# A change to a kernel

A Trainium2 kernel in raw Bass. Each change is traced through the code before it is run; then its result is given, and at the end why.

## The inputs

From the reference program:

~~~python
kernel_name = 'mk_adaln_d1_jaxref_r4_66d669'
~~~

The reference program's inputs, by name, type and shape:

~~~text
L0_attn_hidden_states: float32 [16, 512, 256]
L0_attn_Wq: float32 [256, 256]
L0_attn_bq: float32 [256]
L0_attn_Wk: float32 [256, 256]
L0_attn_bk: float32 [256]
L0_attn_Wv: float32 [256, 256]
L0_attn_bv: float32 [256]
L0_attn_dist_emb: float32 [511, 16]
L0_attn_Wo: float32 [256, 256]
L0_attn_bo: float32 [256]
L0_attn_ln_gamma: float32 [256]
L0_attn_ln_beta: float32 [256]
L0_ffn_w_router: float32 [8, 256]
L0_ffn_b_router: float32 [8]
L0_ffn_w_experts: float32 [8, 256, 256]
L0_ffn_b_experts: float32 [8, 256]
L0_c: float32 [16, 256]
L0_wmod: float32 [256, 1536]
~~~

## The kernel

This version passes the check below. Parts that the changes do not touch are left out, as marked.

~~~python
from contextlib import ExitStack
import concourse.bass as bass
from concourse import mybir
F32 = mybir.dt.float32
BF16 = mybir.dt.bfloat16
U32 = mybir.dt.uint32
ALU = mybir.AluOpType
ACT = mybir.ActivationFunctionType
P = 128
NB, S, E = 16, 512, 256
H = 16
D = E // H
M = 256
KC = E // P
TT = S // P
NE = 8
EPS_LN = 1e-5
EPS_ATTN = 1e-12
A_PARTS = (0, 1, 2, 0, 1, 0)
B_PARTS = (0, 0, 0, 1, 1, 2)
ROWS = len(A_PARTS) * D
D_B_PARTS = (0, 0, 1, 1, 2, 0)
LOADED = ((0, 0, 2 * D), (5 * D, 2 * D, D))
COPIED = ((2 * D, 0, 2 * D), (4 * D, 0, D))
SD = 3 * D
LOADS = 16 * len(LOADED)
GB = P // H
EARLY = 12
NG = NB // GB
CW = 64
NC = S // CW
TB = 128
NT = S // TB
TAB = 2 * S
# ... lines 35 to 37 left out
QW = TB // NQ
SA, CA1, GAG, GAB, SB, CB1, GB_ = range(7)
NMOD = 7
def later(engine, semaphore, value):
    if isinstance(value, int) and value <= 0:
        return
    engine.wait_ge(semaphore, value)
def rows_of(parts):
    runs, at = [], 0
    while at < len(parts):
        n = 1
        while at + n < len(parts) and parts[at + n] == parts[at] + n:
            n += 1
        runs.append((at * D, parts[at] * D, n * D))
        at += n
    return runs
A_RUNS, B_RUNS = rows_of(A_PARTS), rows_of(B_PARTS)
T_PAIR = 2 * D
T_Q_LOADED, T_Q_COPY = ((0, 0, T_PAIR), (4 * D, 2 * D, D), (5 * D, 0, D)), T_PAIR
T_K_LOADED, T_K_COPY = ((0, 0, T_PAIR), (2 * D, 2 * D, D), (3 * D, 0, D)), 2 * T_PAIR
def modulation(nc, ins, mod_d, tab_d):
    ctx = ExitStack()
    with ctx:
        def sb(name, shape, dt=F32):
            return ctx.enter_context(nc.sbuf_tensor(name, shape, dt))
        def sem(name):
            return ctx.enter_context(nc.semaphore(name))
        cT = sb("m_cT", [P, KC, NB])
        en = sb("m_en", [P, KC, NB])
        den = sb("m_den", [P, KC, NB])
        rec = sb("m_rec", [P, KC, NB])
        act = sb("m_silu", [P, KC, NB])
        wmod = sb("m_wmod", [P, KC, 6 * E])
        gamma = sb("m_gamma", [NB, E])
        beta = sb("m_beta", [NB, E])
        up = sb("m_up", [NB, 2, E])
        dn = sb("m_dn", [NB, 2, E])
# ... lines 75 to 82 left out
        parts = sb("m_parts", [D, 3, TAB], BF16)
# ... lines 84 to 89 left out
        step = sem("m_step")
# ... lines 91 to 93 left out
        stored = sem("m_stored")
        with nc.Block() as block:
            @block.sync
            def _(sp):
                sp.dma_start(cT[:], ins["cT"].rearrange("(k p) b -> p k b", p=P)).then_inc(loaded, 16)
                sp.dma_start(eT[:, 0:2 * M - 1], ins["eT"]).then_inc(e_loaded, 16)
                sp.dma_start(wmod[:], ins["wmod"].rearrange("(k p) n -> p k n", p=P)).then_inc(loaded, 16)
                sp.dma_start(gamma[:], ins["gamma"].partition_broadcast(NB)).then_inc(loaded, 16)
                sp.dma_start(beta[:], ins["beta"].partition_broadcast(NB)).then_inc(loaded, 16)
                sp.wait_ge(table_done, 1)
                for row, part in enumerate(D_B_PARTS):
                    sp.dma_start(tab_d[row * D:(row + 1) * D, :], parts[:, part, :]).then_inc(stored, 16)
                sp.wait_ge(mod_done, 1)
                sp.dma_start(mod_d[:, :, :], mod[:]).then_inc(stored, 16)
                sp.wait_ge(stored, 16 * (len(D_B_PARTS) + 1))
            @block.scalar
            def _(act_e):
                act_e.wait_ge(loaded, 64)
                nc.scalar.activation(en[:], cT[:], ACT.Exp, scale=-1.0).then_inc(exp_done, 1)
            @block.tensor
            def _(pe):
# ... lines 115 to 121 left out
            def _(dve):
                done = [0, 0]
                def then(instruction):
                    done[0] += 1
                    instruction.then_inc(step, 1)
# ... lines 127 to 167 left out
def projections(nc, ins, mod_d, tab_d, h_d, n_d, rows_d, v_d, nat, n_stored, early, nb=NB):
    tab, k_early, tab_loaded, k_loaded, k_copied = early
    ctx = ExitStack()
    with ctx:
        def sb(name, shape, dt=F32):
            return ctx.enter_context(nc.sbuf_tensor(name, shape, dt))
        def ps(name, shape, dt=F32):
            return ctx.enter_context(nc.psum_tensor(name, shape, dt))
        def sem(name):
            return ctx.enter_context(nc.semaphore(name))
# ... lines 178 to 181 left out
        ident = sb("a_ident", [P, P])
# ... lines 183 to 189 left out
        inv = sb("a_inv", [P, 2, TT])
# ... lines 191 to 195 left out
        part = sb("a_part", [P, 2, 2, 3, KC, S], BF16)
# ... lines 197 to 212 left out
        step = sem("a_step")
# ... lines 214 to 228 left out
        def n_out(m):
            pair, s = divmod(m, 3)
# ... lines 231 to 236 left out
        with nc.Block() as block:
            @block.sync
            def _(sp):
                for i, name in enumerate(("wq", "wk")):
                    sp.dma_start(wqk[:, i], ins[name].rearrange("(k p) n -> p k n", p=P)).then_inc(w_loaded, 16)
                    sp.dma_start(bqk[:, i], ins["b" + name[1]]).then_inc(w_loaded, 16)
                sp.dma_start(wv[:], ins["wv"].rearrange("(k p) n -> p k n", p=P)).then_inc(w_loaded, 16)
                sp.dma_start(bv[:], ins["bv"].partition_broadcast(P)).then_inc(w_loaded, 16)
                def store_nat(g, i):
                    to = n_d[i][g].rearrange("r (p t) n -> p r (t n)", t=TT)
                    for s in range(3):
                        out, value = n_out(6 * (GB * g + GB - 1) + 3 * i + s)
                        sp.wait_ge(out, value)
                        sp.dma_start(to[:, s * D:(s + 1) * D, :],
                                     nat[:, i, s * D:(s + 1) * D].rearrange("p r t n -> p r (t n)")
                                     ).then_inc(n_stored[i][s], 16)
                def load_early():
                    sp.dma_start(tab[:], tab_d[:, :]).then_inc(tab_loaded, 16)
                    for s in range(3):
                        sp.wait_ge(n_stored[1][s], 16)
# ... lines 257 to 261 left out
                def store_rows(b, i):
# ... lines 263 to 265 left out
                    to = rows_d[i][b].rearrange("(c r) h w -> c (r h) w", c=3 * KC).rearrange("c p w -> p c w")
                    sp.dma_start(to, part[:, u, i].rearrange("p s c w -> p (s c) w")).then_inc(rows_stored[u][i], 16)
                for b in range(nb):
# ... lines 269 to 273 left out
                    if b and b % GB == 0:
                        store_nat(b // GB - 1, 1)
                    sp.wait_ge(vs_done, b + 1)
                    sp.dma_start(v_d[b], vs[:, u].rearrange("p h t d -> p (h t d)")).then_inc(v_stored[u], 16)
# ... lines 278 to 288 stand in the diff
                    for i in range(2):
                        sp.wait_ge(rows_stored[u][i], 16 * (nb // 2))
            @block.gpsimd
            def _(pool):
                def load(b):
                    u = b % 2
                    later(pool, h_done, b - 1)
                    pool.dma_start(x[:, u], x_v[b]).then_inc(x_loaded[u], 16)
                    pool.dma_start(md[:, u], mod_d[b, SA:CA1 + 1, :].partition_broadcast(P)).then_inc(x_loaded[u], 16)
                load(0)
                load(1)
                nc.gpsimd.memset(ident[:], 0.0).then_inc(ident_zero, 1)
                pool.wait_ge(ident_zero, 1)
                nc.gpsimd.affine_select(out=ident[:], in_=ident[:], compare_op=ALU.not_equal, fill=1.0,
                                        base=0, pattern=[[-1, P]], channel_multiplier=1).then_inc(ident_step, 1)
                pool.wait_ge(ident_step, 1)
                nc.gpsimd.tensor_copy(identb[:], ident[:]).then_inc(ident_done, 1)
                for b in range(nb):
# ... lines 307 to 310 left out
                    nc.gpsimd.tensor_tensor(h[:, u], xn[:, u], md[:, u, 1:2, :].to_broadcast([P, TT, E]),
                                            ALU.mult).then_inc(h_step, 1)
# ... lines 313 to 326 left out
            def _(pe):
# ... lines 328 to 357 left out
                def turn_part(b, i, s):
# ... lines 359 to 364 left out
                    for t in range(TT):
                        for c in range(KC):
                            src = part[:, u, i, s, c, :].rearrange("p (m t) -> p t m", t=TT)[:, t, :]
# ... lines 368 to 391 left out
            def _(act):
# ... lines 393 to 414 left out
                def empty_parts(b, i, s):
# ... lines 416 to 418 left out
                    to, src = nat_of(b, m)
# ... lines 420 to 441 left out
            def _(dve):
# ... lines 443 to 497 left out
                def empty_parts(b, i):
# ... lines 499 to 501 left out
                    to, src = nat_of(b, m)
# ... lines 503 to 520 left out
def distances(nc, n_d, r_d, nat, n_stored, early, ng=NG):
    tab, k_early, tab_loaded, k_loaded, k_copied = early
    ctx = ExitStack()
    with ctx:
        def sb(name, shape, dt=F32):
            return ctx.enter_context(nc.sbuf_tensor(name, shape, dt))
        def sem(name):
            return ctx.enter_context(nc.semaphore(name))
        UNIT = 1024
        QL = UNIT // TB
# ... lines 531 to 535 left out
        COPIES = len(COPIED)
# ... lines 537 to 562 left out
        with nc.Block() as block:
            @block.gpsimd
            def _(pool):
# ... lines 566 to 590 left out
            def _(pe):
# ... lines 592 to 601 left out
                def k_unit(i, n):
# ... lines 603 to 606 left out
                    for a in range(KR):
                        c = n * KR + a
                        at = base(i) + TB - 1 - c
# ... lines 610 to 622 left out
            def _(act):
                def load(x, source, loaded):
                    for row, first, rows in LOADED:
                        act.dma_start(x[row:row + rows].rearrange("r l n -> r (l n)"),
                                      source[first:first + rows].rearrange("r l n -> r (l n)")).then_inc(loaded, 16)
                def load_q(i, c):
                    g, rc, lc = tiles[i]
                    at = lc * TB + c * QW
                    later(act, q_units, NU * (i - 1) + UQ * (c + 1))
                    for s in range(3):
                        act.wait_ge(n_stored[0][s], 16 * (g + 1))
                    load(q[c], n_d[0][g, :, at:at + QW, :], q_loaded[c])
                def load_k(i, c):
                    g, rc, lc = tiles[i]
                    at = rc * TB + c * QW
                    later(act, k_units, NU * (i - 1) + UQ * (c + 1))
                    for s in range(3):
                        act.wait_ge(n_stored[1][s], 16 * (g + 1))
                    load(k[c], n_d[1][g, :, at:at + QW, :], k_loaded[c])
                def fill(i, n):
                    act.wait_ge(k_units, NU * i + n + 1)
                    if n == 0:
                        if i == 1:
                            for part in range(2):
                                for s in range(3):
                                    act.wait_ge(n_stored[part][s], 16 * NG)
# ... lines 649 to 654 left out
                for i in range(NTILE):
                    for n in range(NU):
                        fill(i, n)
                        if i == 0 and n % 2 == 1 and n // 2 in range(3, NQ + 2):
                            if n == 7:
                                for s in range(3):
                                    act.wait_ge(n_stored[0][s], 16 * NG)
# ... lines 662 to 667 left out
            def _(dve):
                for i in range(NTILE):
                    dve.wait_ge(k_out, NU * (i + 1))
                    for n in range(NU):
                        dve.wait_ge(q_units, NU * i + n + 1)
                        part = r[i % 2][:, n * QL:(n + 1) * QL, :]
                        nc.vector.tensor_tensor(part, pq[n % 2][:], part, ALU.add).then_inc(q_added, 1)
            @block.sync
# ... lines 676 to 681 stand in the diff
                        at = lc * TB * TB + p * PART * TB
                        sp.dma_start(r_d[g][rc, :, at:at + PART * TB],
                                     r[i % 2][:, p * PART:(p + 1) * PART, :].rearrange("n l r -> n (l r)")
# ... lines 685 to 691 stand in the diff
            return ctx.enter_context(nc.sbuf_tensor(name, shape, dt))
        def ps(name, shape):
            return ctx.enter_context(nc.psum_tensor(name, shape, F32))
        def sem(name):
            return ctx.enter_context(nc.semaphore(name))
        GH = 4
        CT = P // GH
        U = 2 * GH
        RR = 6
        RING = 2
        SLOTS = 2 * H
        NH, NGR = nb * H, nb * H // GH
        BG = H // GH
        GT = GH * TT
        ident = sb("t_ident", [P, P])
        qa = sb("t_qa", [ROWS, 1, SLOTS, S], BF16)
        kb = sb("t_kb", [ROWS, 1, SLOTS, S], BF16)
        vv = sb("t_v", [P, 2, GH, TT, D])
        vx = sb("t_vx", [P, 2, GH, TT, 2, D])
        r = sb("t_r", [P, RR, NT, TT, TB])
        neg = sb("t_neg", [P, RING, TT, S])
        low = sb("t_low", [P, RING, TT])
# ... lines 714 to 732 stand in the diff
        HEAD = 16 * NT
        scored = sem("t_scored")
        added = sem("t_added")
        pool_sub = sem("t_pool_sub")
        act_sub = sem("t_act_sub")
        turned = sem("t_turned")
# ... lines 739 to 751 stand in the diff
                    step_of(step, j)
            for step in range(2, NH // U):
                for j in range(U):
                    step_of(step, j)
            for j in range(heads_after):
                step_of(NH // U, j)
        with nc.Block() as block:
            @block.gpsimd
            def _(pool):
                nc.gpsimd.memset(vx[:], 1.0).then_inc(ident_zero, 1)
                nc.gpsimd.memset(ident[:], 0.0).then_inc(ident_zero, 1)
                pool.wait_ge(ident_zero, 2)
                nc.gpsimd.affine_select(out=ident[:], in_=ident[:], compare_op=ALU.not_equal, fill=1.0,
                                        base=0, pattern=[[-1, P]], channel_multiplier=1).then_inc(ident_done, 1)
                def subtract(n, j, t):
                    pool.wait_ge(added, TT * n + t + 1)
                    nc.gpsimd.tensor_scalar(neg[:, j % RING, t, :], neg[:, j % RING, t, :],
                                            low[:, j % RING, t:t + 1], None, ALU.subtract).then_inc(pool_sub, 1)
                def copy_v(step, k):
                    G = 2 * step + k
# ... lines 772 to 812 stand in the diff
                    later(sp, added, TT * (n - RR + 1))
                    for c in range(NT):
                        src = r_d[g][c, n - g * P, 0:NT * TB * TB].rearrange("(p x) -> p x", x=TT * TB)
                        sp.dma_start(r[:, n % RR, c].rearrange("p t r -> p (t r)"), src).then_inc(r_loaded[n % RR], 16)
                def load_v(b, k):
                    G = BG * b + k
                    later(sp, v_copied, G - 1)
                    sp.dma_start(vv[:, k % 2].rearrange("p h t d -> p (h t d)"),
# ... lines 821 to 832 stand in the diff
                        load_r(g, H * b + j, j)
# ... lines 834 to 841 stand in the diff
                        batch(g, first, u)
                    for pair in range(first + 1, last):
                        for u in range(2):
# ... lines 845 to 852 stand in the diff
            def _(pe):
                pe.wait_ge(ident_done, 1)
                def score(n, j, t):
                    later(pe, added, TT * n + t - 1)
                    lhs = qa[:, 0, n % SLOTS, :].rearrange("r (p t) -> r t p", t=TT)[:, t, :]
                    nc.tensor.matmul(p_s[t % 2][:], lhs, kb[:, :, n % SLOTS, :],
                                     start=True, stop=True).then_inc(scored, 1)
                def turn(n, j, t):
                    if t < 2:
                        pe.wait_ge(pool_sub, 2 * n + t + 1)
# ... lines 863 to 866 left out
                    for c in range(TT):
                        last = nc.tensor.transpose(p_t[t // 2][:, t % 2, c, :],
                                                   neg[:, j % RING, t, c * P:(c + 1) * P], ident[:])
                    last.then_inc(turned, 1)
                def weigh(G, par, c):
                    if c == 0:
                        pe.wait_ge(exped, 2 * GH * (G + 1))
                        pe.wait_ge(v_copied, G + 1)
                        later(pe, emptied, G)
                    for j in range(GH):
                        last = nc.tensor.matmul(p_c[j * CT:(j + 1) * CT, :],
                                                vx[:, par, j, c].rearrange("p o d -> p (o d)"),
# ... lines 879 to 896 stand in the diff
                    for t in range(TT):
                        k = TT * j + t
                        nxt = n + (t + 1) // TT
                        if not fixed or nxt < NH:
                            score(nxt, j + (t + 1) // TT, (t + 1) % TT)
                        if not fixed or 1 <= n <= NH:
                            turn(n - 1, j - 1, t)
                        G = 2 * step + k // GT - 1
# ... lines 905 to 922 stand in the diff
                    batch(b)
                batch(nb - 1, last=True)
                for j in range(GH + 3):
                    head(NH // U, j)
            @block.vector
            def _(dve):
                def add(n, j, t, step):
                    dve.wait_ge(scored, TT * n + t + 1)
# ... lines 931 to 934 left out
                    nc.vector.tensor_tensor_reduce(out=neg[:, j % RING, t, :].rearrange("p (c r) -> p c r", r=TB),
                                                   in0=p_s[t % 2][:].rearrange("p (c r) -> p c r", r=TB),
# ... lines 937 to 949 stand in the diff
                    for t in range(TT):
# ... lines 951 to 961 stand in the diff
                def subtract(n, j, t):
                    act.wait_ge(added, TT * n + t + 1)
                    nc.scalar.activation(neg[:, j % RING, t, :], neg[:, j % RING, t, :], ACT.Identity,
                                         bias=low[:, j % RING, t:t + 1], scale=-1.0).then_inc(act_sub, 1)
                def exp(n, j, half, G):
                    act.wait_ge(turned, TT * n + 2 * half + 2)
                    if j % GH == 0 and half == 0:
                        later(act, weighed, TT * (G - 1))
                    to = eT[:, j // GH % 2, j % GH, :, 2 * half:2 * half + 2, :].rearrange("p c t q -> p t c q")
                    nc.scalar.activation(to, p_t[half][:], ACT.Exp, scale=(1.0 if half else -1.0)).then_inc(exped, 1)
                def empty(G):
                    act.wait_ge(weighed, TT * (G + 1))
                    later(act, ctx_stored[G % CS], STORE * (G // CS))
                    nc.scalar.activation(cs[:, G % CS, :], p_c[:], ACT.Copy).then_inc(emptied, 1)
                def head(step, j):
                    n = U * step + j
                    fixed = isinstance(n, int)
                    if not fixed or n < NH:
                        subtract(n, j, 2)
                    if not fixed or 1 <= n <= NH:
                        exp(n - 1, (j - 1) % U, 1, 2 * step + (j - 1) // GH)
                    if not fixed or n < NH:
                        subtract(n, j, 3)
# ... lines 985 to 1014 stand in the diff
            return ctx.enter_context(nc.sbuf_tensor(name, shape, dt))
        def ps(name, shape):
            return ctx.enter_context(nc.psum_tensor(name, shape, F32))
        def sem(name):
            return ctx.enter_context(nc.semaphore(name))
        EP = NE // 2
        NV = EP - 1
        SEG = 32
        BR = 3 * SEG
        ident = sb("e_ident", [P, P])
# ... lines 1025 to 1030 left out
        be = sb("e_be", [BR, E])
# ... lines 1032 to 1035 left out
        h = sb("e_h", [P, 2, TT, E])
        x = sb("e_x", [P, 2, TT, E])
# ... lines 1038 to 1043 stand in the diff
        st = sb("e_stats", [P, TT, 6])
        mv = sb("e_mv", [P, TT, 2])
        var = sb("e_var", [P, TT])
        root = sb("e_root", [P, TT])
        inv = sb("e_inv", [P, TT])
# ... lines 1049 to 1052 left out
        h2T = sb("e_h2T", [P, 2, KC, S])
        lg = sb("e_logits", [P, TT, NE])
        best = sb("e_best", [P, TT, NE])
        at = sb("e_at", [P, TT, NE], U32)
        atf = sb("e_atf", [P, TT, NE])
        first = sb("e_first", [P, TT, NE])
# ... lines 1059 to 1068 left out
        pX = [ps(f"e_pX{i}", [P, 2, E]) for i in range(EP)]
        pR = pT[:, 0, 0:TT * NE].rearrange("p (t e) -> p t e", t=TT)
        pM = pT[0:BR, 1, 0:S // 2].bitcast(BF16).rearrange("e (t p) -> e t p", t=TT)
# ... lines 1072 to 1079 left out
        wo_loaded = sem("e_wo_loaded")
        bo_loaded = sem("e_bo_loaded")
# ... lines 1082 to 1087 stand in the diff
        sums_done = sem("e_sums_done")
        a_done = sem("e_a_done")
        step = sem("e_step")
# ... lines 1091 to 1112 left out
        x_v = ins["x"].rearrange("b (p t) e -> b p t e", t=TT)
        h_v = h_d.rearrange("b (p t) e -> b p t e", t=TT)
        out_v = out.rearrange("b (p t) e -> b p t e", t=TT)
        with nc.Block() as block:
            @block.sync
            def _(sp):
                def load(b):
# ... lines 1120 to 1125 stand in the diff
                    later(sp, h2_done, b - 1)
                    sp.dma_start(md[:, u], mod_d[b, GAG:CB1 + 1, :].partition_broadcast(P)).then_inc(in_loaded[u], 16)
                sp.dma_start(wo[:], ins["wo"].rearrange("(k p) n -> p k n", p=P)).then_inc(wo_loaded, 16)
                sp.dma_start(bo[:], ins["bo"].partition_broadcast(P)).then_inc(bo_loaded, 16)
                load(0)
                sp.dma_start(wr[:], ins["wr"].rearrange("(k p) n -> p k n", p=P)).then_inc(w_loaded, 16)
                sp.dma_start(br[:], ins["br"].partition_broadcast(P)).then_inc(w_loaded, 16)
                sp.wait_ge(be_zero, 1)
                for s in range(3):
                    sp.dma_start(be[s * SEG:s * SEG + NE, :], ins["be"]).then_inc(be_loaded, 16)
# ... lines 1136 to 1143 stand in the diff
                nc.gpsimd.memset(be[:], 0.0).then_inc(be_zero, 1)
                nc.gpsimd.memset(mask3[:], 0.0).then_inc(mask_zero, 1)
                pool.wait_ge(ident_zero, 1)
                nc.gpsimd.affine_select(out=ident[:], in_=ident[:], compare_op=ALU.not_equal, fill=1.0,
                                        base=0, pattern=[[-1, P]], channel_multiplier=1).then_inc(ident_step, 1)
                pool.wait_ge(ident_step, 1)
                nc.gpsimd.tensor_copy(identb[:], ident[:]).then_inc(ident_done, 1)
                pool.wait_ge(bo_loaded, 16)
                def sums(b):
                    u = b % 2
                    pool.wait_ge(in_loaded[u], 48 * (b // 2 + 1))
                    later(pool, a_done, b - 1)
                    later(pool, x1_done, b - 1)
                    for t in range(TT):
                        last = nc.gpsimd.tensor_tensor(hb[:, u, t, :], h[:, u, t, :], bo[:], ALU.add)
                    last.then_inc(sums_done, 1)
# ... lines 1160 to 1165 stand in the diff
                    pool.wait_ge(odd_step, (NV - 1) * (tile + 1))
                    pool.wait_ge(last_two_done, tile + 1)
# ... lines 1168 to 1176 left out
                    nc.gpsimd.tensor_tensor(y[:, u, t, :], y[:, u, t, :], gb[:, u, :], ALU.mult).then_inc(y_step, 1)
                    pool.wait_ge(y_step, NY * (tile + 1))
                    nc.gpsimd.tensor_tensor(y[:, u, t, :], y[:, u, t, :], x1[:, u, t, :], ALU.add).then_inc(y_done, 1)
                def store(b):
                    u = b % 2
                    pool.wait_ge(y_done, TT * (b + 1))
                    pool.dma_start(out_v[b], y[:, u]).then_inc(y_stored[u], 16)
                    if b + 2 < nb:
# ... lines 1185 to 1196 stand in the diff
                for u in range(2):
                    pool.wait_ge(y_stored[u], 16 * (nb // 2))
            @block.tensor
            def _(pe):
                pe.wait_ge(ident_done, 1)
# ... lines 1202 to 1208 stand in the diff
                            last = nc.tensor.matmul(pA[:, t, :], cT[:, u, k, t * P:(t + 1) * P], wo[:, k, :],
                                                    start=(k == 0), stop=(k == KC - 1))
                    last.then_inc(attn_done, 1)
                def turn_h2(b):
                    pe.wait_ge(h2_done, b + 1)
                    later(pe, mT_out, b)
                    for t in range(TT):
                        for c in range(KC):
                            last = nc.tensor.transpose(pT[:, c, t * P:(t + 1) * P], h2[:, t, c * P:(c + 1) * P], ident[:])
# ... lines 1218 to 1276 left out
            def _(act):
# ... lines 1278 to 1291 left out
                def take_first_odd(b, t):
# ... lines 1293 to 1296 left out
                    nc.scalar.activation(odd[:, u, t, :], pX[0][:, 1, :], ACT.Copy,
                                         scale=mask[:, u, t, 1:2]).then_inc(odd_first, 1)
                def take_last_two(b, t):
                    u = b % 2
                    act.wait_ge(x_unit, EP * (TT * b + t + 1))
                    for i in range(2):
                        last = nc.scalar.activation(last_two[:, u, t, i, :], pX[EP - 1][:, i, :], ACT.Copy,
                                                    scale=mask[:, u, t, NE - 2 + i:NE - 1 + i])
# ... lines 1305 to 1327 left out
            def _(dve):
# ... lines 1329 to 1332 left out
                def split_biases():
# ... lines 1334 to 1342 left out
                    for s in range(3):
                        rows = slice(s * SEG, (s + 1) * SEG)
# ... lines 1345 to 1411 left out
                def combine(b, t, first=0, last_n=NV):
# ... lines 1413 to 1415 left out
                    for n in range(first, last_n):
# ... lines 1417 to 1422 left out
                        nc.vector.scalar_tensor_tensor(even[:, u, t, :], pX[n][:, 0, :], m[:, 2 * n:2 * n + 1],
                                                       even[:, u, t, :], ALU.mult, ALU.add).then_inc(even_step, 1)
                        if n:
                            if n > 1:
                                dve.wait_ge(odd_step, (NV - 1) * tile + n - 1)
                            nc.vector.scalar_tensor_tensor(odd[:, u, t, :], pX[n][:, 1, :], m[:, 2 * n + 1:2 * n + 2],
# ... lines 1429 to 1434 stand in the diff
                split_biases()
                for b in range(nb):
# ... lines 1437 to 1448 left out
def program(nc, ins, out):
    def scratch(name, shape, dt=F32):
        return nc.dram_tensor(name, shape, dt, kind="Internal").ap()
    mod_d = scratch("mod_scratch", [NB, NMOD, E])
    tab_d = scratch("table_scratch", [ROWS, TAB], BF16)
    h_d = scratch("h_scratch", [NB, S, E])
    v_d = scratch("v_scratch", [NB, P, H, TT, D])
# ... lines 1456 to 1461 stand in the diff
        nat = ctx.enter_context(nc.sbuf_tensor("ad_nat", [P, 2, SD, TT, P], BF16))[:]
        tab = ctx.enter_context(nc.sbuf_tensor("ad_tab", [ROWS, TAB], BF16))
        k_early = ctx.enter_context(nc.sbuf_tensor("ad_k", [ROWS, 2, QW, P], BF16))[:]
        def sem(name):
            return ctx.enter_context(nc.semaphore(name))
        n_stored = [[sem(f"ad_n_stored{i}_{s}") for s in range(3)] for i in range(2)]
        tab_loaded = sem("ad_tab_loaded")
        k_loaded = [sem(f"ad_k_loaded{c}") for c in range(NQ)]
        k_copied = [sem(f"ad_k_copied{c}") for c in range(NQ)]
# ... lines 1471 to 1478 stand in the diff
    from concourse.bass_utils import run_bass_kernel_spmd
    a = {n: np.asarray(v) for n, v in inputs.items()}
    def attn(name):
        return a["L0_attn_" + name]
    def by_d(w):
        return w.reshape(-1, H, D).transpose(0, 2, 1).reshape(-1, E)
    arrays = {
        "x": attn("hidden_states"), "cT": a["L0_c"].T, "wmod": a["L0_wmod"], "eT": attn("dist_emb").T,
# ... lines 1487 to 1494 left out
    maps, ins = {}, {}
    for name, array in arrays.items():
        array = np.ascontiguousarray(array)
        maps["in_" + name] = array
        ins[name] = nc.dram_tensor("in_" + name, array.shape, mybir.dt.from_np(array.dtype), kind="ExternalInput").ap()
# ... lines 1500 to 1502 left out
~~~

## The check

Each version is built for the chip and then run in the instruction-level simulator with its race detector on. The run must end, and the outputs must be finite and agree with the reference within bounds. A version can fail by a data race, a semaphore race, a deadlock, NaN or inf, wrong values, a read of memory that it has not written, or a refusal by the build. The simulator fills memory that was never written with NaN and refuses most reads of bytes that still belong to an earlier tile. The race detector takes semaphore waits and drains, with what follows from them, as order. Queue order serves between TensorE's matmuls and transposes, except in the row-tile case below; on another engine it does not order a compute instruction's write after an earlier compute instruction's read, whatever the distance. It also counts as data races, when nothing orders them, two engines on one PSUM bank and 32-partition quadrant, reads included; two matmuls from different row tiles of one tiling mode into one bank and quadrant; and two Pool instructions in which different Q7 cores both read or both write the same 16 partitions, the cores being counted from each operand's start partition. A wait on an engine's compute instruction covers its earlier compute instructions. Most reads of SBUF or PSUM bytes last written under another tensor's name are refused, padding included.

## Change 1, to the kernel above

~~~diff
--- before.py
+++ after.py
@@ -278,11 +278,10 @@
                     store_rows(b, 0)
                     if b == nb - 1:
                         store_rows(b, 1)
-                    if b % GB == GB - 1:
-                        store_nat(b // GB, 0)
+                    if b == GB - 1:
+                        store_nat(0, 0)
                     if b == EARLY:
                         load_early()
-                store_nat(NG - 1, 1)
                 for u in range(2):
                     sp.wait_ge(h_stored[u], 16 * (nb // 2))
                     sp.wait_ge(v_stored[u], 16 * (nb // 2))
@@ -676,6 +675,12 @@
             def _(sp):
                 UP = NU // NP
                 PART = TB // NP
+                for x in range(2):
+                    to = n_d[x][NG - 1].rearrange("r (p t) n -> p r (t n)", t=TT)
+                    for s in range(3):
+                        sp.dma_start(to[:, s * D:(s + 1) * D, :],
+                                     nat[:, x, s * D:(s + 1) * D].rearrange("p r t n -> p r (t n)")
+                                     ).then_inc(n_stored[x][s], 16)
                 for i, (g, rc, lc) in enumerate(tiles):
                     for p in range(NP):
                         sp.wait_ge(q_added, NU * i + UP * (p + 1))
@@ -685,7 +690,7 @@
                                      ).then_inc(r_stored[i % 2], 16)
                 for u in range(2):
                     sp.wait_ge(r_stored[u], 16 * NP * NTILE // 2)
-def attention(nc, rows_d, v_d, r_d, cT_d, nb=NB):
+def attention(nc, rows_d, v_d, r_d, cT_d, sums_d, inv_d, nb=NB):
     ctx = ExitStack()
     with ctx:
         def sb(name, shape, dt=F32):
@@ -714,19 +719,18 @@
         eT = sb("t_eT", [P, 2, GH, TT, TT, P])
         CS = 3
         cs = sb("t_cs", [P, CS, S])
-        inv = sb("t_inv", [P, TT, GH])
-        wide = sb("t_wide", [P, GT, CT])
+        sums = sb("t_sums", [P, H * S // P])
+        inv = sb("t_inv", [P, H * S // P])
         tiny = sb("t_tiny", [P, 8])
         p_s = [ps(f"t_ps{i}", [P, S]) for i in range(2)]
         p_t = [ps(f"t_pt{i}", [P, 2, TT, P]) for i in range(2)]
         p_c = ps("t_pc", [P, S])
-        p_i = ps("t_pi", [P, S])
         ident_zero = sem("t_ident_zero")
         ident_done = sem("t_ident_done")
-        batch_loaded = sem("t_batch_loaded")
-        BATCH = 16 * (len(T_Q_LOADED) + len(T_K_LOADED))
-        COPIES = (10, 11, 12, 14)
-        batch_copied = sem("t_batch_copied")
+        batch_loaded = [sem(f"t_batch_loaded{i}") for i in range(2)]
+        NPAIR = len(A_PARTS)
+        HALF = 16 * 2 * NPAIR
+        AHEAD = 6
         v_loaded = [sem(f"t_v_loaded{i}") for i in range(2)]
         v_copied = sem("t_v_copied")
         r_loaded = [sem(f"t_r_loaded{i}") for i in range(RR)]
@@ -739,13 +743,19 @@
         exped = sem("t_exped")
         weighed = sem("t_weighed")
         emptied = sem("t_emptied")
-        summed = sem("t_summed")
+        sums_loaded = sem("t_sums_loaded")
         inverted = sem("t_inverted")
-        widened = sem("t_widened")
-        spread = sem("t_spread")
-        scaled = sem("t_scaled")
+        inv_stored = sem("t_inv_stored")
         ctx_stored = [sem(f"t_ctx_stored{i}") for i in range(CS)]
-        STORE = 16 * GH
+        STORE = 16 * (GH + 1)
+        LAG = 3
+        def load_rows(engine, b, half, pair, x):
+            tensor, parts = ((qa, A_PARTS), (kb, B_PARTS))[x]
+            first = H // 2 * half
+            at = b % 2 * H + first
+            engine.dma_start(tensor[pair:ROWS:NPAIR, 0, at:at + H // 2, :].rearrange("d h w -> d (h w)"),
+                             rows_d[x][b, parts[pair] * D:(parts[pair] + 1) * D, first:first + H // 2
+                                       ].rearrange("d h w -> d (h w)")).then_inc(batch_loaded[half], 16)
         def rounds(engine, step_of, heads_after):
             for step in range(2):
                 for j in range(U):
@@ -772,41 +782,17 @@
                     pool.wait_ge(v_loaded[k], 16 * (step + 1))
                     later(pool, weighed, TT * (G - 1))
                     nc.gpsimd.tensor_copy(vx[:, k, :, :, 0, :], vv[:, k]).then_inc(v_copied, 1)
-                def widen(G):
-                    pool.wait_ge(inverted, G + 1)
-                    later(pool, spread, G)
-                    nc.gpsimd.tensor_copy(wide[:], inv[:].rearrange("p t j -> p (t j)").unsqueeze(2)
-                                          .to_broadcast([P, GT, CT])).then_inc(widened, 1)
                 def head(step, j):
                     n = U * step + j
                     fixed = isinstance(n, int)
                     if not fixed or n < NH:
                         for t in range(2):
                             subtract(n, j, t)
-                    if j % GH == 1 and (not fixed or 2 * GH <= n):
-                        widen(2 * step + j // GH - 2)
                     if j % GH == 1 and (not fixed or n < NH):
                         copy_v(step, j // GH)
-                def copy_rows(b, i, subtracted):
-                    heads = slice(b % 2 * H + GH * i, b % 2 * H + GH * (i + 1))
-                    pool.wait_ge(batch_loaded, BATCH * (b + 1))
-                    later(pool, pool_sub, subtracted)
-                    nc.gpsimd.tensor_copy(
-                        qa[T_Q_COPY:T_Q_COPY + T_PAIR, 0, heads, :].rearrange("r h w -> r (h w)").bitcast(F32),
-                        qa[0:T_PAIR, 0, heads, :].rearrange("r h w -> r (h w)").bitcast(F32)).then_inc(batch_copied, 1)
-                    pool.wait_ge(batch_copied, 2 * (BG * b + i) + 1)
-                    nc.gpsimd.tensor_copy(
-                        kb[T_K_COPY:T_K_COPY + T_PAIR, :, heads, :].rearrange("r c h w -> r c (h w)").bitcast(F32),
-                        kb[0:T_PAIR, :, heads, :].rearrange("r c h w -> r c (h w)").bitcast(F32)).then_inc(batch_copied, 1)
-                    pool.wait_ge(batch_copied, 2 * (BG * b + i) + 2)
                 pool.wait_ge(ident_done, 1)
-                for i in range(BG):
-                    copy_rows(0, i, 0)
                 for n in range(NH + GH + 2):
                     head(n // U, n % U)
-                    b, j = n // H + 1, n % H
-                    if b < nb and j in COPIES:
-                        copy_rows(b, COPIES.index(j), 2 * (n + 1))
             @block.sync
             def _(sp):
                 def load_r(g, n, j):
@@ -821,12 +807,23 @@
                                  v_d[b, :, k * GH:(k + 1) * GH].rearrange("p h t d -> p (h t d)")
                                  ).then_inc(v_loaded[k % 2], 16)
                 def store(b, k):
-                    sp.wait_ge(scaled, BG * b + k + 1)
                     G = BG * b + k
+                    sp.wait_ge(emptied, G + 1)
                     for j in range(GH):
                         row = (GH * k + j) * D
                         sp.dma_start(cT_d[b, row:row + D, :], cs[j * CT:j * CT + D, G % CS, :]
                                      ).then_inc(ctx_stored[G % CS], 16)
+                    sp.dma_start(sums_d[b, GH * k:GH * (k + 1), :], cs[D:P:CT, G % CS, :]).then_inc(ctx_stored[G % CS], 16)
+                def load_sums(b):
+                    for i in range(CS):
+                        sp.wait_ge(ctx_stored[i], STORE * ((BG * b + BG - 1 - i) // CS + 1))
+                    later(sp, inverted, b)
+                    sp.dma_start(sums[:], sums_d[b].rearrange("h s -> (h s)").rearrange("(p x) -> p x", p=P)
+                                 ).then_inc(sums_loaded, 16)
+                def store_inv(b):
+                    sp.wait_ge(inverted, b + 1)
+                    sp.dma_start(inv_d[b].rearrange("h s -> (h s)").rearrange("(p x) -> p x", p=P), inv[:]
+                                 ).then_inc(inv_stored, 16)
                 def batch(g, pair, u):
                     b = 2 * pair + u
                     for j in range(H):
@@ -834,8 +831,18 @@
                         k = j // GH
                         if j % GH == 0:
                             load_v(b, k)
-                        if j % GH == 1 and BG * b + k >= 4:
-                            store(b + (k - 4) // BG, (k - 4) % BG)
+                        done, step = divmod(H * b + j - AHEAD, H)
+                        if 0 <= done < nb - 1 and step < 2 * NPAIR:
+                            if step == 0:
+                                later(sp, scored, TT * H * done)
+                            for x in range(2):
+                                load_rows(sp, done + 1, step // NPAIR, step % NPAIR, x)
+                        if j % GH == 1 and BG * b + k >= LAG:
+                            store(b + (k - LAG) // BG, (k - LAG) % BG)
+                        if j == 5 and b >= 2:
+                            store_inv(b - 2)
+                        if j == 13 and b >= 1:
+                            load_sums(b - 1)
                 for g in range(NG):
                     first, last = g * GB // 2, (g + 1) * GB // 2 - 1
                     for u in range(2):
@@ -845,8 +852,10 @@
                             batch(g, pair, u)
                     for u in range(2):
                         batch(g, last, u)
-                for k in range(BG - 4, BG):
+                for k in range(BG - LAG, BG):
                     store(nb - 1, k)
+                store_inv(nb - 2)
+                sp.wait_ge(inv_stored, 16 * (nb - 1))
                 for i in range(CS):
                     sp.wait_ge(ctx_stored[i], STORE * ((NGR - 1 - i) // CS + 1))
             @block.tensor
@@ -879,18 +888,6 @@
                                                 eT[:, par, j, c].rearrange("p t q -> p (t q)"),
                                                 start=(c == 0), stop=(c == TT - 1))
                     last.then_inc(weighed, 1)
-                def sums(G):
-                    pe.wait_ge(emptied, G + 1)
-                    later(pe, scaled, G)
-                    for t in range(TT):
-                        last = nc.tensor.transpose(p_i[:, t * P:(t + 1) * P], cs[:, G % CS, t * P:(t + 1) * P], ident[:])
-                    last.then_inc(summed, 1)
-                def widen(G):
-                    pe.wait_ge(widened, G + 1)
-                    for t in range(TT):
-                        last = nc.tensor.transpose(p_i[:, t * P:(t + 1) * P],
-                                                   wide[:, t * GH:(t + 1) * GH, :].rearrange("p j w -> p (j w)"), ident[:])
-                    last.then_inc(spread, 1)
                 def head(step, j):
                     n = U * step + j
                     fixed = isinstance(n, int)
@@ -905,18 +902,13 @@
                         if k % GT in (6, 14) and 0 <= G < NGR:
                             for c in range(2):
                                 weigh(G, (k // GT - 1) % 2, (k % GT - 6) // 4 + c)
-                        G = 2 * step + k // GT - 2
-                        if k % GT == 4 and (not fixed or 0 <= G < NGR):
-                            sums(G)
-                        if k % GT == 9 and (not fixed or 0 <= G < NGR):
-                            widen(G)
-                pe.wait_ge(batch_copied, 2)
+                pe.wait_ge(batch_loaded[0], HALF)
                 score(0, 0, 0)
                 def batch(b, last=False):
                     for s in range(H // U):
                         for j in range(U):
-                            if j % GH == GH - 1 and not (last and s == H // U - 1 and j == U - 1):
-                                pe.wait_ge(batch_copied, 2 * (BG * b + (U * s + j) // GH + 2))
+                            if j == U - 1 and not (last and s == H // U - 1):
+                                pe.wait_ge(batch_loaded[1 - s], HALF * (b + 1 + s))
                             head(H // U * b + s, j)
                 batch(0)
                 for b in range(1, nb - 1):
@@ -937,13 +929,10 @@
                                                    in1=r[:, n % RR, :, t, :], scale=-0.25,
                                                    scalar=3.0e38, op0=ALU.add, op1=ALU.min,
                                                    accum_out=low[:, j % RING, t:t + 1]).then_inc(added, 1)
-                def invert(G):
-                    dve.wait_ge(summed, G + 1)
-                    sums = p_i[:].rearrange("p (t j w) -> p t j w", j=GH, w=CT)[:, :, :, D]
-                    nc.vector.reciprocal(inv[:], sums).then_inc(inverted, 1)
-                def scale(G):
-                    dve.wait_ge(spread, G + 1)
-                    nc.vector.tensor_tensor(cs[:, G % CS, :], cs[:, G % CS, :], p_i[:], ALU.mult).then_inc(scaled, 1)
+                def invert(b):
+                    dve.wait_ge(sums_loaded, 16 * (b + 1))
+                    later(dve, inv_stored, 16 * b)
+                    nc.vector.reciprocal(inv[:], sums[:]).then_inc(inverted, 1)
                 def head(step, j):
                     n = U * step + j
                     fixed = isinstance(n, int)
@@ -951,11 +940,8 @@
                         k = TT * j + t
                         if not fixed or n < NH:
                             add(n, j, t, step)
-                        G = 2 * step + k // GT - 2
-                        if k % GT == 5 and (not fixed or 0 <= G < NGR):
-                            invert(G)
-                        if k % GT == 11 and (not fixed or 0 <= G < NGR):
-                            scale(G)
+                        if t == 3 and n % H == H - 2 and H <= n < NH:
+                            invert(n // H - 1)
                 rounds(dve, head, GH + 3)
             @block.scalar
             def _(act):
@@ -985,30 +971,21 @@
                         exp(n, j, 0, 2 * step + j // GH)
                     if j % GH == GH - 1 and (not fixed or 7 <= n):
                         empty(2 * step + j // GH - 1)
-                pieces = [(qa, rows_d[0], run) for run in T_Q_LOADED] + [(kb, rows_d[1], run) for run in T_K_LOADED]
-                def load(b, piece):
-                    u = b % 2
-                    tensor, src, (row, stored, rows) = pieces[piece]
-                    act.dma_start(tensor[row:row + rows, 0, u * H:(u + 1) * H, :].rearrange("r h w -> r (h w)"),
-                                  src[b, stored:stored + rows].rearrange("r h w -> r (h w)")).then_inc(batch_loaded, 16)
-                def batch(b, last=False):
+                def batch(b):
                     for s in range(H // U):
                         for j in range(U):
                             head(H // U * b + s, j)
-                            for piece in range(len(pieces)):
-                                if 3 * piece // 2 == U * s + j and not last:
-                                    if piece == 0:
-                                        later(act, scored, TT * H * b)
-                                    load(b + 1, piece)
-                for piece in range(len(pieces)):
-                    load(0, piece)
+                for half in range(2):
+                    for pair in range(NPAIR):
+                        for x in range(2):
+                            load_rows(act, 0, half, pair, x)
                 batch(0)
                 for b in range(1, nb - 1):
                     batch(b)
-                batch(nb - 1, last=True)
+                batch(nb - 1)
                 for j in range(GH):
                     head(NH // U, j)
-def experts(nc, ins, mod_d, h_d, cT_d, out, nb=NB):
+def experts(nc, ins, mod_d, h_d, cT_d, sums_d, inv_d, out, nb=NB):
     ctx = ExitStack()
     with ctx:
         def sb(name, shape, dt=F32):
@@ -1038,6 +1015,9 @@
         md = sb("e_mod", [P, 2, 4, E])
         gb = sb("e_gb", [P, 2, E])
         cT = sb("e_cT", [P, 2, KC, S])
+        ib = sb("e_inv_rows", [P, 2, KC, S])
+        last_sums = sb("e_sums", [P, H * S // P])
+        last_inv = sb("e_last_inv", [P, H * S // P])
         hb = sb("e_hb", [P, 2, TT, E])
         xb = sb("e_xb", [P, 2, TT, E])
         a = sb("e_a", [P, TT, E])
@@ -1082,6 +1062,10 @@
         w_loaded = sem("e_w_loaded")
         NW = 16 * 4
         ctx_loaded = [sem(f"e_ctx_loaded{u}") for u in range(2)]
+        sums_loaded = sem("e_sums_loaded")
+        inverted = sem("e_inverted")
+        inv_stored = sem("e_inv_stored")
+        ctx_scaled = sem("e_ctx_scaled")
         in_loaded = [sem(f"e_in_loaded{u}") for u in range(2)]
         gb_loaded = [sem(f"e_gb_loaded{u}") for u in range(2)]
         attn_done = sem("e_attn_done")
@@ -1120,6 +1104,12 @@
                     u = b % 2
                     later(sp, attn_done, b - 1)
                     sp.dma_start(cT[:, u], cT_d[b].rearrange("(k p) l -> p k l", p=P)).then_inc(ctx_loaded[u], 16)
+                    if b == nb - 1:
+                        sp.wait_ge(inv_stored, 16)
+                    for row in range(H):
+                        k, part = divmod(row, P // D)
+                        sp.dma_start(ib[part * D:(part + 1) * D, u, k, :], inv_d[b, row].partition_broadcast(D)
+                                     ).then_inc(ctx_loaded[u], 16)
                     later(sp, sums_done, 2 * (b - 1))
                     sp.dma_start(h[:, u], h_v[b]).then_inc(in_loaded[u], 16)
                     sp.dma_start(x[:, u], x_v[b]).then_inc(in_loaded[u], 16)
@@ -1136,8 +1126,14 @@
                 for k in range(KC):
                     sp.dma_start(we[:, k, :], ins["we"][k * P:(k + 1) * P, :]).then_inc(w_loaded, 16)
                 load(1)
+                sp.dma_start(last_sums[:], sums_d[nb - 1].rearrange("h s -> (h s)").rearrange("(p x) -> p x", p=P)
+                             ).then_inc(sums_loaded, 16)
                 for b in range(2, nb):
                     load(b)
+                    if b == 2:
+                        sp.wait_ge(inverted, 1)
+                        sp.dma_start(inv_d[nb - 1].rearrange("h s -> (h s)").rearrange("(p x) -> p x", p=P), last_inv[:]
+                                     ).then_inc(inv_stored, 16)
             @block.gpsimd
             def _(pool):
                 nc.gpsimd.memset(ident[:], 0.0).then_inc(ident_zero, 1)
@@ -1160,6 +1156,10 @@
                     for t in range(TT):
                         last = nc.gpsimd.tensor_tensor(xb[:, u, t, :], x[:, u, t, :], md[:, u, 1, :], ALU.add)
                     last.then_inc(sums_done, 1)
+                def scale(b):
+                    u = b % 2
+                    pool.wait_ge(ctx_loaded[u], 16 * (H + 1) * (b // 2 + 1))
+                    nc.gpsimd.tensor_tensor(cT[:, u], cT[:, u], ib[:, u], ALU.mult).then_inc(ctx_scaled, 1)
                 def finish(b, t):
                     u, tile = b % 2, TT * b + t
                     pool.wait_ge(even_step, NV * (tile + 1))
@@ -1185,12 +1185,15 @@
                         pool.dma_start(gb[:, u], mod_d[b + 2, GB_, :].partition_broadcast(P)).then_inc(gb_loaded[u], 16)
                 for u in range(2):
                     pool.dma_start(gb[:, u], mod_d[u, GB_, :].partition_broadcast(P)).then_inc(gb_loaded[u], 16)
+                scale(0)
                 sums(0)
+                scale(1)
                 sums(1)
                 for b in range(nb):
                     for t in range(TT - 1):
                         finish(b, t)
                     if b + 2 < nb:
+                        scale(b + 2)
                         sums(b + 2)
                     finish(b, TT - 1)
                     store(b)
@@ -1202,7 +1205,7 @@
                 pe.wait_ge(wo_loaded, 16)
                 def project(b):
                     u = b % 2
-                    pe.wait_ge(ctx_loaded[u], 16 * (b // 2 + 1))
+                    pe.wait_ge(ctx_scaled, b + 1)
                     later(pe, bias_out, b - 1)
                     for t in range(TT):
                         for k in range(KC):
@@ -1429,6 +1432,8 @@
                                                            odd[:, u, t, :], ALU.mult, ALU.add).then_inc(odd_step, 1)
                 attn_norm(0)
                 x1_norm(0)
+                dve.wait_ge(sums_loaded, 16)
+                nc.vector.reciprocal(last_inv[:], last_sums[:]).then_inc(inverted, 1)
                 dve.wait_ge(w_loaded, NW)
                 dve.wait_ge(mask_zero, 1)
                 route(0)
@@ -1456,6 +1461,8 @@
     n_d = [scratch(f"{x}_by_place_scratch", [NG, SD, S, P], BF16) for x in "qk"]
     rows_d = [scratch(f"{x}_rows_scratch", [NB, SD, H, S], BF16) for x in "qk"]
     cT_d = scratch("ctx_scratch", [NB, E, S])
+    sums_d = scratch("sums_scratch", [NB, H, S])
+    inv_d = scratch("inv_scratch", [NB, H, S])
     r_d = [scratch(f"r{g}_scratch", [NT, P, RPITCH]) for g in range(NG)]
     modulation(nc, ins, mod_d, tab_d)
     with ExitStack() as ctx:
@@ -1471,8 +1478,8 @@
         early = tab, k_early, tab_loaded, k_loaded, k_copied
         projections(nc, ins, mod_d, tab_d, h_d, n_d, rows_d, v_d, nat, n_stored, early)
         distances(nc, n_d, r_d, nat, n_stored, early)
-    attention(nc, rows_d, v_d, r_d, cT_d)
-    experts(nc, ins, mod_d, h_d, cT_d, out)
+    attention(nc, rows_d, v_d, r_d, cT_d, sums_d, inv_d)
+    experts(nc, ins, mod_d, h_d, cT_d, sums_d, inv_d, out)
 def kernel(**inputs):
     import numpy as np
     import concourse.bacc as bacc
~~~

### Trace

1. Inventory, in diff order.
   - projections: group 1's two `store_nat` calls go, and `store_nat(0, 0)` stays at b=7.
   - distances sync: six DMAs now store `nat` to `n_d[x][NG - 1]`, incrementing `n_stored`.
   - attention: `p_i`, `wide` and their semaphores go. `sums`, a reshaped `inv`, `batch_loaded[2]`, `load_rows`, `LAG = 3` and `AHEAD = 6` arrive.
   - attention pool: `widen` and `copy_rows` go.
   - attention sync: `store` also writes `sums_d`. `load_sums`, `store_inv` and row loads are added.
   - attention tensor: `sums` and `widen` go, and the waits are now on `batch_loaded`.
   - attention vector: `invert(b)` runs once a batch.
   - attention scalar: only batch 0's rows are loaded here.
   - experts: `ib`, `last_sums` and `last_inv` arrive. Pool `scale(b)` is added and `project` waits on `ctx_scaled`.
   - program: `sums_d` and `inv_d` are added.

2. Moved `nat` store. GB=8 and NG=2. Group 0 goes out at b=7 (part 0) and b=8 (part 1), and `load_early` at b=12 still waits `n_stored[1][s]` at 16. Does the new block read `nat` before it is complete? It is a later Block, entered after projections' engines finish theirs. Consumers of group 1 wait for 32 (`16 * (g + 1)`), which needs these DMAs. Shapes equal those of `store_nat`. Nothing is found here.

3. Row layout. Old qa parts by row block are (0,1,0,1,2,0) and old kb parts are (0,1,2,0,0,1), giving pairs 00, 11, 02, 10, 20, 01. The new `A_PARTS`/`B_PARTS` pairs are 00, 10, 20, 01, 11, 02, the same set. `tensor[pair:ROWS:NPAIR]` covers rows pair, pair+6, ..., which is 16 rows for d=0..15, in both tensors. The contraction over 96 rows is unchanged. The partition step sits in dim 0 of the SBUF pattern, where the Trainium skill's SBUF page puts partition movement for engines and DMAs alike. Each of the 96 rows is written before use if the waits hold.

4. Slot reuse. At sync position 16b+6, step 0 waits `scored` at 64b, so batches up to b-1 are scored, and batch b+1 overwrites batch b-1's slots. Steps 0 to 5 (j=6..11) load half 0, steps 6 to 9 (j=12..15) load half 1, and steps 10 and 11 fall at j=0,1 of the next batch. Data-wise the overwrite is closed by the `scored` wait.

5. `batch_loaded[0]` counts. Each batch adds HALF = 16*2*6 = 192. TensorE waits 192*(b+1) before head 16b-1. Could batch b+1's half 0 increments meet that wait? They follow `scored` >= 64b, which includes score(16b-1, 3), issued after the wait. So TensorE has passed it, and this semaphore is ordered.

6. `batch_loaded[1]` counts. TensorE executes `pe.wait_ge(batch_loaded[1 - s], HALF * (b + 1 + s))` with s=0 at j=7, so it waits 192*(b+1) before head 16b+7. Batch b+1's first half 1 DMAs are at sync j=12. What is the strongest thing sync has awaited by then?
   - `load_r` at n=16b+12: `later(sp, added, TT * (n - RR + 1))` = 4*(16b+7). Heads 0..16b+6 are added.
   - Score(16b+6, 3) is issued at t=2 of head 16b+6. The wait in question comes only before head 16b+7.
   - `load_v(b, 3)` waits `v_copied` >= 4b+2, whose last copy is at pool head 16b+5.
   - `store` at j=9 waits `emptied` for G=4b-1, at ScalarE head 16b+3.
   None of these implies that TensorE has passed the wait.

7. Numbers for batch 0. ScalarE issued its 12 half 1 DMAs at the start. If one is late, TensorE stops before head 7 having issued scores through (7,0). VectorE can bring `added` to 28 and then 29. Sync at n=12 needs 28, so it passes, and issues `load_rows` for batch 1, half 1, pair 0, x=0 and x=1: 32 increments on `batch_loaded[1]`. At n=13 it needs 32 and stops. So `wait_ge(batch_loaded[1], 192)` can be met by ten own DMAs plus two of batch 1. Does anything order those two groups otherwise? They sit on different queues here, and in later batches on one queue. The Trainium skill's DMA page states that DMAs are not ordered even on one queue, and that two in flight on one semaphore can satisfy a wait early. Sync never waits on `batch_loaded`. The suspicion stands, one head short of being closed.

8. Middle and last trips. For b=7, the 192*8 wait is before head 119. Sync at n=124 needs added 4*119=476, heads 0..118. The gap is the same. Batch 7's last half 1 DMAs went out at n=112 and 113 with no completion wait before. For b=14, batch 15's loads repeat it; for b=15 none are issued, since `done < nb - 1`.

9. Sums path. `vx` keeps ones in its second D columns, so partitions 16, 48, 80 and 112 of `cs` hold the sums, and `cs[D:P:CT]` picks them. `load_sums(b-1)` at j=13 follows `store` of G=4b on a shared slot semaphore. Can G=4b's increments stand in for G=4b-3's? `empty(4b)` waits `ctx_stored[G % CS]` at STORE*(G//CS) before `emptied`, and `store` waits for that. Ordered.

10. Inversion. `invert(b)` runs at head 14 of batch b+1 and waits for sync's j=13 load, while `store_inv` at j=5 needs an inversion two positions past the previous batch's j=12. r rows for those heads are already loaded, so no cycle forms. `sums` is refilled after `inverted` >= b, and `inv` is rewritten after `inv_stored` >= 16b.

11. Experts. Each `ctx_loaded[u]` trip adds 16*17. Load b+2 waits `attn_done` >= b+1, which follows `ctx_scaled` >= b+1 and so the pool's wait. Batch 15's inverse is written by sync after load(2) and awaited through `inv_stored`. The `scale` operands are SBUF F32 on Pool, which is legal. The space total cannot be formed, since tensors are left out.

12. Weighing: the certain structural flaw is the unordered half 1 increments of step 7, present on every schedule as a missing order even if timing hides it. It is a wait that increments of two batches can meet. A data race on `qa`/`kb` would be its consequence. The forecast is a semaphore race on `batch_loaded[1]`.

Verdict before the run: it fails with a semaphore race (chance of passing: 22 in 100).

### Result

The version failed with a semaphore race.

~~~text
SemaphoreRace: SP (I-18075) increments semaphore 174:t_batch_loaded1 from 192 to 208 and is not ordered after PE (I-20465)'s wait for it >= 192, which can be met by Activation (I-33594) (incremented it to 16), Activation (I-33595) (incremented it to 32), Activation (I-33596) (incremented it to 48), Activation (I-33597) (incremented it to 64), Activation (I-33598) (incremented it to 80), Activation (I-33599) (incremented it to 96), Activation (I-33600) (incremented it to 112), Activation (I-33601) (incremented it to 128), Activation (I-33602) (incremented it to 144), Activation (I-33603) (incremented it to 160), Activation (I-33604) (incremented it to 176), Activation (I-33605) (incremented it to 192) and also by Activation (I-33595) (incremented it to 32), Activation (I-33596) (incremented it to 48), Activation (I-33597) (incremented it to 64), Activation (I-33598) (incremented it to 80)
~~~

## Trying a fix

Steps 6 and 7 found it: semaphore 174 is `batch_loaded[1]`, PE's wait for 192 is the one before head 7, the twelve Activation increments are batch 0's, and SP's 192 to 208 comes from batch 1. The second half needs its own wait on `scored`.

~~~diff
--- before.py
+++ after.py
@@ -834,6 +834,6 @@
                         done, step = divmod(H * b + j - AHEAD, H)
                         if 0 <= done < nb - 1 and step < 2 * NPAIR:
-                            if step == 0:
-                                later(sp, scored, TT * H * done)
+                            if step % NPAIR == 0:
+                                later(sp, scored, TT * (H * done + U * (step // NPAIR)))
                             for x in range(2):
                                 load_rows(sp, done + 1, step // NPAIR, step % NPAIR, x)
~~~

At step 6 sync now waits for 4*(16b+8) scores, the last issued in head 16b+7 after the PE wait, so every later half 1 increment is ordered. Half 0 keeps its wait. No cycle forms: sync stands at n=16b+12, with the r rows and batch b's half 1 rows for those scores already issued. No space or semaphore is added. The remaining risk is a fault elsewhere in the new sums or experts code. Chance of passing: 85 in 100.

The patched version passed the check.

The pass confirms that waiting for 4*(16b+8) scores orders half 1's increments; it was not run on a chip. The patch cures the fault. It gives up some run-ahead: SyncE at position 16b+12, where it formerly waited for `added` at 4*(16b+7) and `v_copied` at 4b+2, now also waits until head 16b+7 is scored. `AHEAD = 7` would be another place, since `load_r` at 16b+13 asks `added` for 4*(16b+8); that was not run.

## Why change 1 failed

The deciding rule is the race detector's: an increment that a wait did not count is safe when it is ordered after the wait, or after the increments that the wait counted. Those of half 1's first two DMAs, at sync position 16b+12, had neither order.

Before the change Pool made the wait on `batch_loaded`, and TensorE waited for Pool's `batch_copied` before scoring a batch's first head. ScalarE's next loads followed those scores, so they followed Pool's wait too.

A chip could be harmed: the Trainium skill's DMA page says that two DMAs in flight on one semaphore can pass a wait before the earlier one lands, so head 8 could be scored from unlanded rows. Not run on a chip.

The trace in hindsight. The forecast was right, and steps 6 and 7 decided it.

Step 5 is false for b=0: "They follow `scored` >= 64b". There the value is 0 and `later` returns without waiting. Batch 1's half 0 loads are ordered instead by `load_r` at n=6, which waits `added` >= 4*(6-6+1) = 4, after TensorE's first wait. The conclusion survives, and the patched version leaves that first trip as it was.

Step 2 rested partly on left-out lines: for part 1, `load_early` waits for group 0's `nat` stores at 16, but what completes those of part 0 before group 1's share `n_stored[0]` is not printed. The patched version's pass shows no second fault there or in the sums and experts code.

To carry over. When prefetch DMAs for the next batch move to another engine but keep one counting semaphore, check for each such semaphore that the first increment of the next batch is ordered after the consumer's wait for the previous batch, or after the increments which that wait counts, using the values the issuing engine has itself awaited and what follows from them. Test the first trip apart, since a `later` with value 0 waits for nothing.
